# A change to a kernel

A Trainium2 kernel in raw Bass. Each change is traced through the code before it is run; then its result is given, and at the end why.

## The inputs

From the reference program:

~~~python
kernel_name = 'mk_flamingo_gated_d1_seqx_r4_f73c15'
~~~

The reference program's inputs, by name, type and shape:

~~~text
x: float32 [64, 128, 256]
ctx_768: float32 [64, 128, 192]
g_xattn: float32 [1]
g_ffn: float32 [1]
L0_xattn_wq: float32 [256, 256]
L0_xattn_bq: float32 [256]
L0_xattn_wk: float32 [192, 256]
L0_xattn_bk: float32 [256]
L0_xattn_wv: float32 [192, 256]
L0_xattn_bv: float32 [256]
L0_xattn_wo: float32 [256, 256]
L0_xattn_bo: float32 [256]
L0_ffn_router_w: float32 [32, 256]
L0_ffn_router_b: float32 [32]
L0_ffn_weights1: float32 [32, 256, 64]
L0_ffn_bias1: float32 [32, 64]
L0_ffn_weights2: float32 [32, 64, 256]
L0_ffn_bias2: float32 [32, 256]
~~~

## The kernel

This version passes the check below. Parts that the changes do not touch are left out, as marked.

~~~python
import concourse.bass as bass
from concourse import mybir
from concourse.alu_op_type import AluOpType as ALU
from contextlib import ExitStack
F32, F16, BF16 = mybir.dt.float32, mybir.dt.float16, mybir.dt.bfloat16
U32, I32 = mybir.dt.uint32, mybir.dt.int32
ACT = mybir.ActivationFunctionType
X = mybir.AxisListType.X
P = 128
BATCHES, D, DC = 64, 256, 192
HEADS, DH = 16, 16
E, H = 32, 64
# ... lines 13 to 15 left out
TOKENS = BATCHES * P
# ... lines 17 to 20 left out
CH = 4
# ... lines 22 to 27 left out
ROW = D + 4
REGION = TOKENS + 2 * P
PADS = (E // 2) * REGION
ROWS = PADS + P
TILES_PAD = P
TILES = TOKENS // P + E
PACK = 4
NG = 8
NT = 16
PAIRS = TILES // 2
NOBODY = 1 << 20
PADS_AT = 8
SLICE = E // GROUPS
class Group:
    def __init__(self, off):
        self.off = off
        self.par, self.tri = off % 2, off % 3
    def plus(self, d):
        return Group(self.off + d)
    def real(self):
        return 0 <= self.off < GROUPS
    def count(self, per, k=0):
        return self.off * per + k
    def halved(self, per, k=0):
        return (self.off // 2) * per + k
    def thirds(self, per, k=0):
        return (self.off // 3) * per + k
def wait(eng, sem, value):
    if isinstance(value, int) and value <= 0:
        return
    eng.wait_ge(sem, value)
def build(nc, x, ctx_t, g2, wq, bq, wk, bk, wv, bv, wo, bo, rw, rb, w1, b1, w2, b2, out):
    es = ExitStack()
    with es:
        def sb(name, shape, dt=F32):
            return es.enter_context(nc.sbuf_tensor(name, shape, dt))
        def pb(name):
            return es.enter_context(nc.psum_tensor(name, [P, 512], F32))
        def sem(name):
            return es.enter_context(nc.semaphore(name))
        q_image = nc.dram_tensor("q_image", [2, KT, 2, DH, HP, GT], F16, kind="Internal").ap()
        k_image = nc.dram_tensor("k_image", [2, KT, 2, DH, HP, GT], F16, kind="Internal").ap()
        rows = nc.dram_tensor("expert_rows", [ROWS, ROW], F32, kind="Internal").ap()
        ident = sb("ident", [P, P])
        tri = sb("tri", [P, P], BF16)
        ones = sb("ones", [P, P], BF16)
# ... lines 74 to 77 left out
        sign_e = sb("sign_e", [P, E])
        base_e = sb("base_e", [P, E])
        run = sb("run", [P, E])
# ... lines 81 to 98 left out
        pad = sb("pad", [P, ROW])
# ... lines 100 to 136 left out
        lg = sb("lg", [P, GB, E])
# ... lines 138 to 140 left out
        hot = sb("hot", [P, GB, E])
        hots = sb("hots", [P, GB, E], BF16)
        posn = sb("posn", [P, GB, E])
        pos = sb("pos", [P, GB])
        posi = sb("posi", [P, GB], U32)
        ids = sb("ids", [P, GB], I32)
        cnt = sb("cnt", [P, E])
        til = sb("til", [P, E])
        end = sb("end", [P, E])
        zero_e = sb("zero_e", [P, E])
        zero_ids = sb("zero_ids", [P, GB], I32)
        eps_c = sb("eps_c", [P, GB])
        minus = sb("minus", [P, GB])
        group_c = sb("group_c", [P, GB], I32)
        carry_p = sb("carry_p", [P, 8])
        carry_v = sb("carry_v", [P, 4])
        jcol = sb("jcol", [P, 1])
        iota_e = sb("iota_e", [P, E])
# ... lines 159 to 169 stand in the diff
        yr = xn2[:].rearrange("p (a u) n -> p a u n", a=2)
        ido = posn[:].rearrange("p b e -> p (b e)")[:, 0:NG].bitcast(U32)
        yo = [buf[:, 2 * u:2 * u + 2, :] for buf in (xin, xn) for u in range(2)]
        gn = (yin_flat.rearrange("p (a u n) -> p a u n", a=2, u=2),
              xres[:].rearrange("p (a u) n -> p a u n", a=2))
        gx = qs[:].rearrange("p a k t -> p (a k t)").rearrange("p (g a u k t) -> p g a u k t", g=2, a=2, u=2, k=KT)
        hs = ks[:].rearrange("p a k t -> p (a k t)")[:, 0:4 * P].rearrange("p (g u t) -> p g u t", g=2, u=2)
        S = [pb("S0"), pb("S1")]
        ST = [pb("ST0"), pb("ST1")]
        AV = [pb("AV0"), pb("AV1")]
        M = [pb("M0"), pb("M1")]
        names = """consts w_in w_in2 w_in3 bqk_in w_raw8 w_hi w_lo g_in tanh_done bias_in bv_wide bvwo_ready
        gb_a gb_done row_in pool_set av_set b2_w b2_hi b2_lo
        ln1_st ln1_mv ln1_sm xn_done y_hi y_t xt_ready xt_hi xt_lo q_ready q_hi q_lo k_ready k_hi k_lo
        v_ready v_done
        s_ready s_max mt_ready m_done st_ready exp_done av_ready av_out o_ready nrm_r nrm_done at_ready
# ... lines 186 to 192 stand in the diff
        y_in = [sem("y_in0"), sem("y_in1")]
        xr_in = [sem("xr_in0"), sem("xr_in1")]
        ew_in = sem("ew_in")
        q_out = sem("q_out")
        k_out = sem("k_out")
        stk = [sem("stk0"), sem("stk1"), sem("stk2")]
# ... lines 199 to 205 stand in the diff
        Q_AT = {4: 0, 5: 1}
        K_AT = {7: 0, 8: 1}
        ROUTE_AT = 3
        RANKS_AT = 11
        X2_AT = {12: 1, 14: 0}
        block = es.enter_context(nc.Block())
# ... lines 212 to 223 stand in the diff
        def tiles_schedule(fstep, lead):
            def pairs(p):
                def get(d):
                    j = p + d
                    return (j, j % 2, j % (NG // 2), j // (NG // 2)) if 0 <= j < PAIRS else None
                return get
            for p in range(-lead, PAIRS + 3):
                fstep(pairs(p))
        @block.sync
        def _(sp):
            def load_x(a):
                if not a.real():
                    return
                wait(sp, s_["xn_done"], a.count(1))
                sp.dma_start(xin[:, :, :],
                             x[a.count(GB):a.count(GB, GB), :, :].rearrange("b p n -> p b n")).then_inc(x_in[a.par], 16)
# ... lines 240 to 247 left out
            sp.dma_start(bo_b[:, :], bo.partition_broadcast(P)).then_inc(s_["bias_in"], 16)
            sp.dma_start(b2raw[:, 1, :], b1).then_inc(s_["bias_in"], 16)
            sp.dma_start(b2raw[:, 0, :], b2).then_inc(s_["bias_in"], 16)
            sp.dma_start(rw_raw[:, :, :], rw.rearrange("(t p) n -> p t n", p=P)).then_inc(s_["bias_in"], 16)
            sp.dma_start(rb_b[:, :], rb.partition_broadcast(P)).then_inc(s_["bias_in"], 16)
            sp.dma_start(wraw2[:, 2:4, :], wo.rearrange("(t p) n -> p t n", p=P)).then_inc(s_["w_in3"], 16)
            sp.wait_ge(s_["pool_set"], 1)
            sp.dma_start(rows[PADS:PADS + P, :], pad[:, :]).then_inc(pad_out, 16)
            for buf in range(3):
                for t in range(KT):
                    sp.dma_start(kstk[64 * t + STACK:64 * t + STACK + 1, buf, :, :],
                                 ms_row[:].unsqueeze(1).to_broadcast([1, HP, GT])).then_inc(s_["row_in"], 16)
            sp.wait_ge(s_["row_in"], 16 * 6)
            def send_max(n1):
                if n1.real():
                    wait(sp, s_["m_done"], n1.count(1, 1))
# ... lines 264 to 269 stand in the diff
                    load_x(s.plus(4))
                if a.real():
                    for t in range(KT):
                        wait(sp, s_["q_hi"], a.count(2, t + 1))
                        sp.dma_start(q_image[a.par, t, 1].rearrange("d j n -> j d n"), qs[:, 0, t, :]
                                     ).then_inc(q_out, 16)
                    for t in range(KT):
                        wait(sp, s_["q_lo"], a.count(2, t + 1))
                        sp.dma_start(q_image[a.par, t, 0].rearrange("d j n -> j d n"), qs[:, 1, t, :]
                                     ).then_inc(q_out, 16)
                    for t in range(KT):
                        wait(sp, s_["k_hi"], a.count(2, t + 1))
                        sp.dma_start(k_image[a.par, t, 0].rearrange("d j n -> j d n"), ks[:, 0, t, :]
                                     ).then_inc(k_out, 16)
                    for t in range(KT):
                        wait(sp, s_["k_lo"], a.count(2, t + 1))
# ... lines 286 to 291 left out
                    sp.dma_start(w2r[:, :], w2[:, p.count(SLICE * D):p.count(SLICE * D, SLICE * D)]).then_inc(ew_in, 16)
                send_max(n1)
                if a.real():
                    def stack(dst, src, first):
                        for t in range(KT):
                            rows_of = 64 * t
                            sp.dma_start(dst[rows_of:rows_of + DH], src[t, first]).then_inc(stk[a.tri], 16)
                            sp.dma_start(dst[rows_of + DH:rows_of + 3 * DH], src[t].rearrange("a d j n -> (a d) j n")
                                         ).then_inc(stk[a.tri], 16)
                    if g.real():
                        wait(sp, s_["st_ready"], g.count(CHUNKS, CHUNKS))
                    wait(sp, q_out, a.count(64, 64))
                    stack(qstk[:, a.tri, :, :], q_image[a.par], 1)
                    wait(sp, k_out, a.count(64, 64))
                    stack(kstk[:, a.tri, :, :], k_image[a.par], 0)
                if n1.real():
# ... lines 308 to 323 stand in the diff
                    for t in range(m, m + NG // 2):
# ... lines 325 to 335 stand in the diff
        @block.gpsimd
        def _(pool):
            g_ = nc.gpsimd
            def carry(site):
                return g_.tensor_tensor(carry_p[:, site:site + 1], zero_e[:, 0:1], zero_e[:, 0:1], ALU.add)
            g_.memset(ident[:], 0.0)
            g_.memset(tri[:], 1.0)
            g_.memset(ones[:], 1.0)
            g_.memset(ones16[:], 1.0)
            g_.memset(half[:], -0.5)
            g_.memset(zero_e[:], 0.0)
            g_.memset(eps_c[:], EPS)
            g_.memset(minus[:], -1.0)
            g_.memset(group_c[:], GT)
            g_.memset(zero_ids[:], 0)
            g_.memset(hots[:], 0.0)
            g_.iota(rank_e[:], pattern=[[-1, E]], base=E, channel_multiplier=0, allow_small_or_imprecise_dtypes=True)
            g_.iota(iota_e[:], pattern=[[1, E]], base=0, channel_multiplier=0, allow_small_or_imprecise_dtypes=True)
            g_.iota(jcol[:], pattern=[[0, 1]], base=0, channel_multiplier=1, allow_small_or_imprecise_dtypes=True)
            g_.iota(ids[:], pattern=[[P, GB]], base=-GT, channel_multiplier=1)
            g_.iota(base_e[:].rearrange("p (i o) -> p i o", o=2), pattern=[[REGION, E // 2], [REGION - 1, 2]],
                    base=0, channel_multiplier=0, allow_small_or_imprecise_dtypes=True)
            g_.iota(sign_e[:].rearrange("p (i o) -> p i o", o=2), pattern=[[0, E // 2], [-2, 2]],
                    base=1, channel_multiplier=0, allow_small_or_imprecise_dtypes=True)
            g_.memset(ms_row[:], MS)
            for n in range(PACK):
                g_.memset(places[:, :, n:n + 1], float(E ** n))
            g_.memset(v[:], 1.0)
            g_.memset(x2[:, :, :, D + 3:D + 4], 0.0)
            g_.memset(pad[:], 0.0).then_inc(s_["consts"], 1)
            pool.wait_ge(s_["consts"], 1)
            g_.memset(pad[:, D + 2:D + 3].bitcast(U32), NOBODY)
            g_.tensor_copy(run[:], base_e[:])
            g_.affine_select(out=tri[:], in_=tri[:], compare_op=ALU.is_gt, fill=0.0, base=0,
                             pattern=[[1, P]], channel_multiplier=-1)
            g_.affine_select(out=ident[:], in_=ident[:], compare_op=ALU.not_equal, fill=1.0, base=0,
                             pattern=[[1, P]], channel_multiplier=-1).then_inc(s_["pool_set"], 1)
            pool.wait_ge(s_["pool_set"], 1)
            def norm_scale(mv, st, ve, rs, nm, shift, k0):
                link = s_[st]
                g_.tensor_tensor(ve, mv[:, :, 1], eps_c[:], ALU.add).then_inc(link, 1)
# ... lines 377 to 379 left out
                g_.tensor_tensor(nm, mv[:, :, 0], rs, ALU.mult).then_inc(link, 1)
                wait(pool, link, k0(3))
                g_.tensor_tensor(shift, nm, minus[:], ALU.mult).then_inc(link, 1)
                wait(pool, link, k0(4))
            def step(s):
                nxt, a, n1, g, f, r = s.plus(4), s.plus(3), s.plus(1), s, s.plus(-1), s.plus(-2)
                if a.real():
# ... lines 387 to 390 left out
                    g_.tensor_tensor(ys[:, 0, :], yin[:, 0, :], zeros, ALU.add).then_inc(s_["y_t"], 1)
                    g_.tensor_tensor(ys[:, 2, :], yin[:, 1, :], zeros, ALU.add).then_inc(s_["y_t"], 1)
                    wait(pool, s_["y_t"], a.count(2, 2))
                    g_.tensor_tensor(ys[:, 1, :], yin[:, 0, :], ys[:, 0, :], ALU.subtract).then_inc(s_["y_hi"], 1)
# ... lines 395 to 398 left out
                    g_.tensor_tensor(ys[H:P, 2, :], yin[H:P, 1, :], ys[H:P, 2, :], ALU.subtract).then_inc(s_["y_hi"], 2)
                    wait(pool, s_["y_hi"], a.count(3, 3))
                if n1.real():
                    wait(pool, s_["ew_hi"], n1.count(2, 2))
                    o1, c1 = n1.count(SLICE * KT * P), SLICE * KT * P
                    g_.tensor_tensor(w1s[:, 1, o1:o1 + c1].rearrange("p (c u n) -> p c u n", u=2, n=H),
                                     w1r[:].rearrange("p (c n) -> p c n", n=H).unsqueeze(2).to_broadcast([P, SLICE * KT, 2, H]),
                                     w1s[:, 0, o1:o1 + c1].rearrange("p (c u n) -> p c u n", u=2, n=H),
                                     ALU.subtract).then_inc(s_["ew_lo"], 1)
                    o2, c2 = n1.count(SLICE * D), SLICE * D
                    g_.tensor_tensor(w2s[:, 1, o2:o2 + c2], w2r[:], w2s[:, 0, o2:o2 + c2],
                                     ALU.subtract).then_inc(s_["ew_lo"], 1)
                if f.real():
                    wait(pool, s_["ln2_mv"], f.count(GB, GB))
                    wait(pool, s_["ids_done"], f.count(2))
                    g_.tensor_tensor(ids[:], ids[:], group_c[:], ALU.add).then_inc(s_["ids_done"], 1)
                    norm_scale(mv2, "ln2_sm", ve2[:], x2[:, f.par, :, D], nm2[:], x2[:, f.par, :, D + 1], lambda k: f.count(4, k))
                    wait(pool, s_["ids_done"], f.count(2, 1))
                    g_.tensor_tensor(x2[:, f.par, :, D + 2].bitcast(I32), ids[:], zero_ids[:], ALU.add).then_inc(s_["ids_done"], 1)
                    wait(pool, s_["x2t_ready"], f.count(2))
                    carry(4 + s.par)
                    for b in range(GB):
                        last = g_.tensor_scalar(xn2[:, b, :], x2[:, f.par, b, 0:D], x2[:, f.par, b, D:D + 1],
                                                x2[:, f.par, b, D + 1:D + 2], ALU.mult, ALU.add)
                    last.then_inc(s_["xn2_done"], 1)
                if g.real():
                    wait(pool, xr_in[g.par], g.halved(16, 16))
                    if g.off == 0:
                        pool.wait_ge(s_["gb_done"], 1)
                    g_.tensor_tensor(xres[:, :, :], xres[:, :, :],
# ... lines 429 to 434 stand in the diff
                                              in_=x2[:, r.par, b, :], in_offset=None).then_inc(scat[r.par], 16)
                if nxt.real():
                    wait(pool, s_["ln1_mv"], nxt.count(GB, GB))
                    norm_scale(mv1, "ln1_sm", ve1[:], rs1[:], nm1[:], ve1[:], lambda k: nxt.count(4, k))
                    wait(pool, s_["xt_ready"], nxt.count(2))
                    carry(s.par)
                    for b in range(GB):
                        last = g_.tensor_scalar(xn[:, b, :], xin[:, b, :], rs1[:, b:b + 1], ve1[:, b:b + 1],
                                                ALU.mult, ALU.add)
                    last.then_inc(s_["xn_done"], 1)
            schedule(step)
            def two_tiles(n, lap):
                wait(pool, s_["f_carry"], lap * (NG // 2) + (n // 2 + 1))
                wait(pool, s_["f_out"], lap * (NG // 2) + (n // 2 + 1))
                carry(6).then_inc(s_["f_carry"], 1)
                for m in (n, n + 1):
                    g_.indirect_dma_start(out=out, out_offset=bass.IndirectOffsetOnAxis(ap=ido[:, m:m + 1], axis=0),
# ... lines 452 to 454 left out
            for lap in range(TILES // NG):
                for n in range(0, NG, 2):
                    two_tiles(n, lap)
        @block.scalar
        def _(act):
# ... lines 460 to 507 left out
            def max_row(n1):
# ... lines 509 to 512 left out
                a_.activation(mrow[:, :], M[1][0:HEADS, :], ACT.Copy, scale=-1.0 / MS).then_inc(s_["m_done"], 1)
# ... lines 514 to 523 left out
            def xt_hi(a, t):
                act.wait_ge(s_["xt_ready"], a.count(2, t + 1))
                wait(act, s_["y_ready"], a.count(2, -6))
                a_.copy(xt[:, 0, t, :], M[t][:]).then_inc(s_["xt_hi"], 1)
            def q_hi(a, t):
                act.wait_ge(s_["q_ready"], a.count(2, t + 1))
                wait(act, q_out, a.count(64))
                a_.activation(qs[:, 0, t, :], M[t][:], ACT.Identity, bias=bqk8[:, 0, t:t + 1]).then_inc(s_["q_hi"], 1)
            def k_hi(a, t):
                act.wait_ge(s_["k_ready"], a.count(2, t + 1))
                wait(act, k_out, a.count(64))
                a_.activation(ks[:, 0, t, :], M[t][:], ACT.Identity, bias=bqk8[:, 1, t:t + 1]).then_inc(s_["k_hi"], 1)
            def x2_whole(a, f, n, t):
# ... lines 537 to 540 left out
                a_.copy(x2t[:, 0, t, :], M[t][:]).then_inc(s_["x2t_hi"], 1)
            def step(s):
# ... lines 543 to 563 left out
                    if f.real():
                        act.wait_ge(s_["lg_ready"], f.count(1, 1))
                    for t in range(KT):
                        act.wait_ge(s_["at_ready"], g.count(2, t + 1))
                        a_.copy(at[:, 0, t, :], S[t][:]).then_inc(s_["at_hi"], 1)
                if a.real():
                    for t in range(2):
                        act.wait_ge(s_["v_ready"], a.count(2, t + 1))
                        wait(act, s_["av_ready"], a.count(CHUNKS, -2 * CHUNKS))
                        heads = 2 * HEADS * VW
                        vv = v[:, a.tri, t * heads:t * heads + heads].rearrange("p (h d) -> p h d", d=VW)[:, :, 0:DH]
                        a_.activation(vv, ST[t][:].rearrange("p (h d) -> p h d", d=DH), ACT.Copy,
                                      scale=1.0 / WS).then_inc(s_["v_done"], 1)
                if s.off == -3:
                    late_weights()
                if p.real():
# ... lines 580 to 589 stand in the diff
                wait(act, s_["f_t"], j + (-3))
                a_.activation(gn[j // 2 % 2][:, i, 1, :], gt[lap % 2][:, 2 * m + 1, 0:D], ACT.Identity,
                              bias=gt[lap % 2][:, 2 * m + 1, D + 1:D + 2], scale=gt[lap % 2][:, 2 * m + 1, D:D + 1]
                              ).then_inc(s_["f_norm1"], 1)
            def moved_hi(p):
                j, i, m, lap = p
                act.wait_ge(s_["f_t"], j + 1)
                wait(act, s_["f_h"], j + (-1))
                a_.copy(gx[:, i, 0, :, :, :], S[i][:].rearrange("p (u k t) -> p u k t", u=2, k=KT)).then_inc(s_["f_hi"], 1)
            def hidden_hi(p):
                j, i, m, lap = p
                act.wait_ge(s_["f_h"], j + 1)
                wait(act, s_["f_y"], j + (-1))
                a_.activation(hs[:, i, :, :], ST[i][:, 0:2 * P].rearrange("p (u t) -> p u t", u=2), ACT.Relu
                              ).then_inc(s_["f_hs"], 1)
            def relu_out(p):
                j, i, m, lap = p
                act.wait_ge(s_["f_y"], j + 1)
                wait(act, s_["f_out"], j + (-1))
# ... lines 609 to 617 left out
        def _(dve):
# ... lines 619 to 623 left out
            def early_weights():
                dve.wait_ge(s_["w_hi"], 2)
                v_.tensor_tensor(wq_s[:, 1, :, :], wraw[:, 0:2, :], wq_s[:, 0, :, :], ALU.subtract).then_inc(s_["w_lo"], 1)
                v_.tensor_tensor(wk_s[:, 1, :, :], wraw[:, 2:4, :], wk_s[:, 0, :, :], ALU.subtract).then_inc(s_["w_lo"], 1)
                dve.wait_ge(s_["w_hi"], 4)
                v_.tensor_tensor(wv_s[:, 1, :, :], wraw2[:, 0:2, :], wv_s[:, 0, :, :], ALU.subtract).then_inc(s_["w_lo"], 1)
                dve.wait_ge(s_["pool_set"], 1)
            def late_weights():
                dve.wait_ge(s_["b2_hi"], 2)
                for n in (E, 3 * E):
                    v_.tensor_tensor(b2hl[n:n + E, :, :], b2raw[n:n + E, :, :], b2hl[n:n + E, :, :], ALU.subtract).then_inc(s_["b2_lo"], 1)
                v_.tensor_tensor(etmp[:, 0:2, :], ident[:, 0:2 * E].rearrange("p (a e) -> p a e", e=E),
                                 ident[:, 2 * E:4 * E].rearrange("p (a e) -> p a e", e=E), ALU.add).then_inc(s_["b2_lo"], 1)
                dve.wait_ge(s_["b2_lo"], 3)
                v_.tensor_tensor(pick16[:], etmp[:, 0, :], etmp[:, 1, :], ALU.add).then_inc(s_["b2_lo"], 1)
                v_.tensor_tensor(rw_s[:, 1, :, :], rw_raw[:], rw_s[:, 0, :, :], ALU.subtract).then_inc(s_["w_lo"], 1)
                dve.wait_ge(s_["bvwo_ready"], 1)
                v_.tensor_tensor(gbias[:], AV[0][:, 0:D], bo_b[:], ALU.add).then_inc(s_["gb_a"], 1)
                dve.wait_ge(s_["gb_a"], 1)
                dve.wait_ge(s_["tanh_done"], 1)
                v_.tensor_scalar(gbias[:], gbias[:], tg[:, 0:1], None, ALU.mult).then_inc(s_["gb_done"], 1)
                dve.wait_ge(s_["w_hi"], 7)
                v_.tensor_tensor(wo_s[:, 1, :, :], wraw2[:, 2:4, :], wo_s[:, 0, :, :], ALU.subtract).then_inc(s_["w_lo"], 1)
# ... lines 647 to 666 left out
            def rank_post(r, n):
                link = s_["rk_link"]
                if n == 0:
                    dve.wait_ge(s_["rk_ready"], r.count(1, 1))
                    v_.tensor_tensor(posn[:], M[0][:, 0:GB * E].rearrange("p (b e) -> p b e", b=GB),
                                     run[:].unsqueeze(1).to_broadcast([P, GB, E]), ALU.add).then_inc(link, 1)
                    dve.wait_ge(link, r.count(3, 1))
                    v_.tensor_tensor(run[:], M[0][:, GB * E:GB * E + E], run[:], ALU.add).then_inc(s_["rk_read"], 1)
                    v_.tensor_tensor(posn[:], posn[:], hot[:], ALU.mult).then_inc(link, 1)
# ... lines 676 to 685 left out
            def lo_part(dst, src, hi, ready, n, done, bias=None):
                dve.wait_ge(s_[ready], n)
                if bias is None:
                    v_.tensor_tensor(dst, src, hi, ALU.subtract).then_inc(s_[done], 1)
                else:
                    v_.scalar_tensor_tensor(out=dst, in0=src, scalar=bias, in1=hi, op0=ALU.add,
                                            op1=ALU.subtract).then_inc(s_[done], 1)
            def logits(f):
                dve.wait_ge(s_["lg_ready"], f.count(1, 1))
                v_.scalar_tensor_tensor(out=lg[:], in0=M[0][:, 0:GB * E].rearrange("p (b e) -> p b e", b=GB), scalar=1.0 / WS,
                                        in1=rb_b[:].unsqueeze(1).to_broadcast([P, GB, E]), op0=ALU.mult, op1=ALU.add
                                        ).then_inc(s_["lg_done"], 1)
            def route(r, n):
                link = s_["route"]
                ranks_e = rank_e[:].unsqueeze(1).to_broadcast([P, GB, E])
                if n == 0:
                    dve.wait_ge(s_["lg_done"], r.count(1, 1))
                    v_.reduce_max(lmax[:], lg[:], X).then_inc(link, 1)
                if n == 1:
                    dve.wait_ge(link, r.count(5, 1))
                    v_.tensor_tensor(pick[:], lg[:], lmax[:].unsqueeze(2).to_broadcast([P, GB, E]), ALU.is_ge).then_inc(link, 1)
                if n == 2:
                    dve.wait_ge(link, r.count(5, 2))
                    v_.tensor_tensor(pick[:], pick[:], ranks_e, ALU.mult).then_inc(link, 1)
# ... lines 710 to 712 left out
                if n == 4:
                    dve.wait_ge(link, r.count(5, 4))
                    v_.tensor_tensor(hot[:], ranks_e, first[:].unsqueeze(2).to_broadcast([P, GB, E]),
                                     ALU.is_equal).then_inc(link, 1)
                if n == 5:
                    dve.wait_ge(link, r.count(5, 5))
                    v_.tensor_tensor(hots[:], hot[:], sign_e[:].unsqueeze(1).to_broadcast([P, GB, E]), ALU.mult
                                     ).then_inc(s_["hot_done"], 1)
            def step(s):
                nxt, a, n1, g, f, r = s.plus(4), s.plus(3), s.plus(1), s, s.plus(-1), s.plus(-2)
                for c in range(CHUNKS):
# ... lines 724 to 732 left out
                    if a.real() and c - 1 in XN_AT:
                        t = XN_AT[c - 1]
                        lo_part(xt[:, 1, t, :], M[t][:], xt[:, 0, t, :], "xt_hi", a.count(2, t + 1), "xt_lo")
                    if a.real() and c - 1 in Q_AT:
                        t = Q_AT[c - 1]
                        lo_part(qs[:, 1, t, :], M[t][:], qs[:, 0, t, :], "q_hi", a.count(2, t + 1), "q_lo", bqk8[:, 0, t:t + 1])
                    if a.real() and c - 1 in K_AT:
                        t = K_AT[c - 1]
                        lo_part(ks[:, 1, t, :], M[t][:], ks[:, 0, t, :], "k_hi", a.count(2, t + 1), "k_lo", bqk8[:, 1, t:t + 1])
# ... lines 742 to 745 left out
                    if f.real() and c - 1 in X2_AT:
                        t = X2_AT[c - 1]
                        lo_part(x2t[:, 1, t, :], M[t][:], x2t[:, 0, t, :], "x2t_hi", f.count(2, 2 - t), "x2t_lo")
                if nxt.real() and n1.real():
                    next_stats(nxt)
                if s.off == -4:
                    next_stats(nxt)
                    early_weights()
                if s.off == -3:
                    late_weights()
                if g.real():
                    banks = [bank[:].rearrange("p (h d) -> p h d", d=32) for bank in (S[0], S[1], AV[0], AV[1])]
                    for part in ((0, 1, 2), (3,)):
# ... lines 759 to 761 left out
                        for b in part:
                            dve.wait_ge(s_["nrm_r"], g.count(4, b + 1))
                            v_.tensor_tensor(an[:, b, :].rearrange("p (h d) -> p h d", d=DH), banks[b][:, :, 0:DH],
                                             rec[:, b, :].unsqueeze(2).to_broadcast([P, HEADS, DH]), ALU.mult
# ... lines 766 to 771 left out
                if g.real():
# ... lines 773 to 776 left out
                    for t in range(2):
                        dve.wait_ge(s_["y_ready"], g.count(2, t + 1))
                        v_.scalar_tensor_tensor(out=x2[:, g.par, 2 * t:2 * t + 2, 0:D],
                                                in0=M[t][:].rearrange("p (b n) -> p b n", b=2), scalar=1.0 / WS,
                                                in1=xres[:, 2 * t:2 * t + 2, :], op0=ALU.mult, op1=ALU.add
                                                ).then_inc(s_["x2_done"], 1)
                if g.real():
                    dve.wait_ge(s_["x2_done"], g.count(2, 2))
            schedule(step)
            link, n = s_["t_link"], [0]
            def then(ins):
                n[0] += 1
                ins.then_inc(link, 1)
                dve.wait_ge(link, n[0])
            def floored(dst, src, add):
                then(v_.tensor_scalar(dst, src, float(add), 1.0 / P, ALU.add, ALU.mult))
# ... lines 793 to 804 stand in the diff
            then(v_.reduce_sum(eidx[:, 0:1], ecmp[:], X))
            then(v_.tensor_scalar(ehot[:], iota_e[:], eidx[:, 0:1], None, ALU.is_equal))
            then(v_.tensor_tensor(etmp[:, 3, :], end[:], til[:], ALU.subtract))
            then(v_.tensor_tensor(etmp[:, 0, :], etmp[:, 3, :], ehot[:], ALU.mult))
            then(v_.tensor_scalar(etmp[:, 3, :], sign_e[:], -1.0, (P - 1) / 2.0, ALU.add, ALU.mult))
# ... lines 810 to 818 stand in the diff
            v_.tensor_scalar(eidx[:, 0:1], eidx[:, 0:1], float(E - 1), None, ALU.min).then_inc(s_["t_cols"], 1)
            dve.wait_ge(s_["t_tr"], 1)
            then(v_.tensor_copy(trow[:, 1, :], M[0][0:1, P:2 * P]))
            packed = pick[0:1].rearrange("p b e -> p (b e)").rearrange("p (w n) -> p w n", n=PACK)
# ... lines 823 to 828 stand in the diff
                wait(dve, s_["f_t"], j + (-3))
                v_.tensor_scalar(gn[j // 2 % 2][:, i, 0, :], gt[lap % 2][:, 2 * m, 0:D], gt[lap % 2][:, 2 * m, D:D + 1],
                                 gt[lap % 2][:, 2 * m, D + 1:D + 2], ALU.mult, ALU.add).then_inc(s_["f_norm"], 1)
            def moved_lo(p):
                j, i, m, lap = p
                dve.wait_ge(s_["f_hi"], j + 1)
                v_.tensor_tensor(gx[:, i, 1, :, :, :], S[i][:].rearrange("p (u k t) -> p u k t", u=2, k=KT),
                                 gx[:, i, 0, :, :, :], ALU.subtract).then_inc(s_["f_lo"], 1)
            def hidden_lo(p):
                j, i, m, lap = p
                dve.wait_ge(s_["f_hs"], j + 1)
                v_.scalar_tensor_tensor(out=hs[H:P, i, :, :], in0=ST[i][H:P, 0:2 * P].rearrange("p (u t) -> p u t", u=2),
                                        scalar=0.0, in1=hs[H:P, i, :, :], op0=ALU.max, op1=ALU.subtract
                                        ).then_inc(s_["f_hlo"], 1)
            def finish(p):
                j, i, m, lap = p
                dve.wait_ge(s_["f_yr"], j + 1)
                for u in range(2):
# ... lines 847 to 853 stand in the diff
                    if p is not None:
                        stage(p)
            tiles_schedule(fstep, lead=2)
        @block.tensor
        def _(pe):
            t_ = nc.tensor
            pe.wait_ge(s_["pool_set"], 1)
            pe.wait_ge(s_["w_lo"], 3)
            def late_weights():
                pe.wait_ge(s_["av_set"], 1)
                pe.wait_ge(s_["bv_wide"], 1)
                pe.wait_ge(s_["w_in3"], 16)
                for t in range(KT):
                    last = t_.matmul(AV[0][:, 0:D], bvb[:, t, :], wraw2[:, 2 + t, :], start=(t == 0), stop=(t == KT - 1))
                last.then_inc(s_["bvwo_ready"], 1)
            def scores_wait(n1, c):
# ... lines 870 to 881 left out
            def score_pairs(n1, g, c):
# ... lines 883 to 889 left out
                for i in range(CH):
                    cols = slice(i * P, (i + 1) * P)
                    if n1.real():
                        row, hp = 64 * (cs // 2), CH * (cs % 2) + i
                        last = t_.matmul(S[(c + 1) % 2][:, cols], qstk[row:row + STACK, n1.tri, hp, tok],
                                         kstk[row:row + STACK, n1.tri, hp, tok], start=True, stop=True)
                        if i == CH - 1:
                            last.then_inc(s_["s_ready"], 1)
                    if g.real():
                        row, hp = 64 * (ct // 2), CH * (ct % 2) + i
                        last = t_.matmul(ST[c % 2][:, cols], kstk[row:row + STACK + 1, g.tri, hp, tok],
                                         qstk[row:row + STACK + 1, g.tri, hp, tok], start=True, stop=True)
                        if i == CH - 1:
                            last.then_inc(s_["st_ready"], 1)
            def times_v(g, c):
# ... lines 905 to 911 left out
                for i in range(CH):
                    h = (b * HEADS + CH * cc + i) * VW
                    last = t_.matmul(AV[b % 2][32 * i:32 * i + VW, cc * P:(cc + 1) * P], v[:, g.tri, h:h + VW],
                                     pt[:, c % NPT, i * P:(i + 1) * P], start=True, stop=True)
                last.then_inc(s_["av_ready"], 1)
            def max_t(n1, a, f):
# ... lines 918 to 922 left out
                for b in range(GB):
                    last = t_.transpose(M[1][0:HEADS, b * P:(b + 1) * P], mx[:, b, :], ident[:])
                last.then_inc(s_["mt_ready"], 1)
            def normed_t(a, n1, f, t):
                if t == 0:
                    pe.wait_ge(s_["xn_done"], a.count(1, 1))
                wait(pe, s_["k_lo"], a.count(2, t - 1) if a.off > 0 else 0)
# ... lines 930 to 933 left out
                for b in range(GB):
                    last = t_.transpose(M[t][:, b * P:(b + 1) * P], xn[:, b, t * P:(t + 1) * P], ident[:])
                last.then_inc(s_["xt_ready"], 1)
            def queries(a, m):
                pe.wait_ge(s_["xt_lo"], a.count(2, 2))
                split_matmul(M[m][:], [(wq_s[:, i, t, m * P:(m + 1) * P], xt[:, j, t, :])
                                       for t in range(KT) for i, j in THREE]).then_inc(s_["q_ready"], 1)
            def keys(a, m):
# ... lines 942 to 945 left out
                split_matmul(M[m][:], [(wk_s[:, i, t, col], ys[:, j, :]) for i, t, j in
                                       ((0, 0, 0), (1, 0, 0), (0, 0, 1), (0, 1, 2), (1, 1, 2))]
                             ).then_inc(s_["k_ready"], 1)
            def x2_t(a, f, r, t):
# ... lines 950 to 957 left out
                for b in range(GB):
                    last = t_.transpose(M[t][:, b * P:(b + 1) * P], xn2[:, b, t * P:(t + 1) * P], ident[:])
                last.then_inc(s_["x2t_ready"], 1)
            def ranks(r, a):
# ... lines 962 to 966 left out
                t_.matmul(M[0][:, 0:GB * E], tri[:], oh, start=True, stop=False)
                for b in range(1, GB):
                    last_b = b == GB - 1
                    t_.matmul(M[0][:, b * E:GB * E], ones[:], oh[:, 0:(GB - b) * E], start=False, stop=last_b)
                for b in range(GB):
                    last = t_.matmul(M[0][:, GB * E:GB * E + E], ones[:], oh[:, b * E:(b + 1) * E],
# ... lines 973 to 976 left out
            def split_matmul(bank, pairs):
                for n, (w, m) in enumerate(pairs):
                    last = t_.matmul(bank, w, m, start=(n == 0), stop=(n == len(pairs) - 1))
                return last
            THREE = ((0, 0), (1, 0), (0, 1))
            def step(s):
# ... lines 983 to 998 left out
                def heads_back(b):
                    pe.wait_ge(s_["av_out"], g.count(4, b + 1))
                    bank = (S[0], S[1], AV[0], AV[1])[b]
                    for cc in range(4):
                        last = t_.transpose(bank[:, cc * P:(cc + 1) * P], ot[:, b, cc * P:(cc + 1) * P], ident[:])
# ... lines 1004 to 1018 left out
                if s.off == -2:
# ... lines 1020 to 1032 left out
                if f.real():
                    pe.wait_ge(s_["x2t_lo"], f.count(2, 2))
                    for b in range(GB):
                        tok = slice(b * P, (b + 1) * P)
                        last = split_matmul(M[0][:, b * E:(b + 1) * E],
                                            [(x2t[:, i, t, tok], rw_s[:, j, t, :]) for t in range(KT) for i, j in THREE])
                    last.then_inc(s_["lg_ready"], 1)
                if g.real():
                    pe.wait_ge(s_["nrm_done"], g.count(4, 4))
                    for t in range(KT):
                        for b in range(GB):
                            last = t_.transpose(S[t][:, b * P:(b + 1) * P], an[:, b, t * P:(t + 1) * P], ident[:])
# ... lines 1045 to 1047 left out
                if s.off == -3:
                    late_weights()
                if g.real():
# ... lines 1051 to 1053 left out
                        pe.wait_ge(s_["k_lo"], a.count(2, 2))
                    if n1.real():
                        pe.wait_ge(s_["m_done"], n1.count(1, 1))
                    for t in range(KT):
                        pe.wait_ge(s_["at_lo"], g.count(2, t + 1))
                        for b in range(GB):
                            tok = slice(b * P, (b + 1) * P)
                            for n, (i, j) in enumerate(THREE):
                                last = t_.matmul(M[b // 2][:, (b % 2) * D:(b % 2) * D + D], at[:, i, t, tok], wo_s[:, j, t, :],
                                                 start=(t == 0 and n == 0 and b % 2 == 0),
                                                 stop=(t == KT - 1 and n == 2 and b % 2 == 1))
                            if t == KT - 1 and b % 2:
                                last.then_inc(s_["y_ready"], 1)
            schedule(step)
            pe.wait_ge(s_["t_cols"], 1)
# ... lines 1069 to 1079 stand in the diff
                    one[t] = pe.snap((words[t // PACK] >> (5 * (t % PACK))) & (E - 1))
                    held[t] = pe.snap(one[t] * D)
            def moved(p):
                j, i, m, lap = p
                pe.wait_ge(s_["f_norm"], j + 1)
                wait(pe, s_["f_lo"], j + (-1))
                for u in range(2):
                    if u:
                        pe.wait_ge(s_["f_norm1"], j + 1)
                    for k in range(KT):
                        col = u * D + k * P
                        last = t_.transpose(S[i][:, col:col + P], gn[j // 2 % 2][:, i, u, k * P:(k + 1) * P], ident[:])
                last.then_inc(s_["f_t"], 1)
            def hidden(p):
                j, i, m, lap = p
                pe.wait_ge(s_["f_lo"], j + 1)
                wait(pe, s_["f_hlo"], j + (-1))
                for u in range(2):
                    e = held[2 * j + u]
                    bank = ST[i][:, u * P:(u + 1) * P]
                    t_.matmul(bank, b2hl[:, 1, 0:P], pick16[:, bass.ds(one[2 * j + u], 1)].to_broadcast([P, P]), start=True, stop=False)
                    for n in range(KT * 3):
                        k, (w, x_) = n // 3, THREE[n % 3]
                        last = t_.matmul(bank, w1s[:, w, bass.ds(e + k * P, P)], gx[:, i, x_, u, k, :],
                                         start=False, stop=(n == KT * 3 - 1))
                last.then_inc(s_["f_h"], 1)
            def output(p):
                j, i, m, lap = p
                pe.wait_ge(s_["f_hlo"], j + 1)
                wait(pe, s_["f_yr"], j + (-1))
                for u in range(2):
                    cols = bass.ds(held[2 * j + u], D)
                    bank = AV[i][:, u * D:(u + 1) * D]
                    t_.matmul(bank, pick16[:, bass.ds(one[2 * j + u], 1)].to_broadcast([P, P]), b2hl[:, 0, :], start=True, stop=False)
                    t_.matmul(bank, hs[:, i, u, :], w2s[:, 0, cols], start=False, stop=False)
                    last = t_.matmul(bank, hs[:, i, u, :], w2s[:, 1, cols], start=False, stop=True)
                last.then_inc(s_["f_y"], 1)
# ... lines 1117 to 1125 stand in the diff
                    hidden(p1)
                if p2 is not None:
                    output(p2)
            tiles_schedule(fstep, lead=0)
def kernel(x, ctx_768, g_xattn, g_ffn, L0_xattn_wq, L0_xattn_bq, L0_xattn_wk, L0_xattn_bk, L0_xattn_wv, L0_xattn_bv,
           L0_xattn_wo, L0_xattn_bo, L0_ffn_router_w, L0_ffn_router_b, L0_ffn_weights1, L0_ffn_bias1,
           L0_ffn_weights2, L0_ffn_bias2):
    import numpy as np
    import concourse.bacc as bacc
    from concourse.bass_utils import run_bass_kernel_spmd
    def arr(a):
        return np.ascontiguousarray(np.asarray(a))
    def tail_twice(a):
        a = np.asarray(a)
        return np.ascontiguousarray(np.concatenate([a, a[P:DC]], axis=0))
    def twice(a):
# ... lines 1142 to 1169 left out
~~~

## The check

Each version is built for the chip and then run in the instruction-level simulator with its race detector on. The run must end, and the outputs must be finite and agree with the reference within bounds. A version can fail by a data race, a semaphore race, a deadlock, NaN or inf, wrong values, a read of memory that it has not written, or a refusal by the build. The simulator fills memory that was never written with NaN and refuses most reads of bytes that still belong to an earlier tile.

## Change 1, to the kernel above

~~~diff
--- before.py
+++ after.py
@@ -159,11 +159,13 @@
         ecmp = sb("ecmp", [P, E])
         eidx = sb("eidx", [P, 2])
         ehot = sb("ehot", [P, E])
-        etmp = sb("etmp", [P, 4, E])
-        ered = sb("ered", [P, 4])
+        etmp = sb("etmp", [P, 5, E])
+        ered = sb("ered", [P, 5])
+        place = sb("place", [P, 3])
+        diag = sb("diag", [P, 2, P], BF16)
+        again = sb("again", [P, P], U32)
         places = sb("places", [1, TILES_PAD // PACK, PACK])
         trow = w1r[0:1, 0:2 * P].bitcast(U32).rearrange("p (a b) -> p a b", a=2)
-        prow = sb("prow", [1, E], U32)
         yin_flat = yin[:].rearrange("p a n -> p (a n)")
         gt = (x2[:].rearrange("p a b n -> p (a b) n"),
               v[:].rearrange("p a n -> p (a n)")[:, 0:NG * ROW].rearrange("p (b n) -> p b n", b=NG))
@@ -186,7 +188,7 @@
         at_hi at_lo xb_done y_ready x2_done ln2_st ln2_mv ln2_sm xn2_done x2t_ready x2t_hi x2t_lo
         lg_ready lg_done route hot_done rk_ready rk_read rk_link pos_done ids_done
         ew_r8 ew_hi ew_lo
-        t_link p_rows t_cols t_tr t_rows
+        t_link t_diag t_wide t_cols t_tr t_rows
         f_norm f_norm1 f_t f_hi f_lo f_h f_hs f_hlo f_y f_yr f_out f_carry""".split()
         s_ = {n: sem(n) for n in names}
         x_in = [sem("x_in0"), sem("x_in1")]
@@ -199,7 +201,7 @@
         m_in = [sem("m_in0"), sem("m_in1")]
         scat = [sem("scat0"), sem("scat1")]
         pad_out = sem("pad_out")
-        pads_done = [sem(f"pads_done{n}") for n in range(E // PADS_AT)]
+        pads_done = sem("pads_done")
         t_in = [sem(f"t_in{n}") for n in range(NT)]
         t_out = [sem(f"t_out{n}") for n in range(NG)]
         XN_AT = {0: 0, 1: 1}
@@ -212,12 +214,6 @@
         def schedule(step):
             for n in range(-4, GROUPS + 2):
                 step(Group(n))
-        def pad_rows(eng, k):
-            for e in range(PADS_AT * k, PADS_AT * k + PADS_AT, PADS_AT // 2):
-                ends = nc.values_load_multi_w_load_instructions(prow[0:1, e:e + PADS_AT // 2], engines=[eng.engine],
-                                                                min_val=0, max_val=PADS)[1]
-                for r in ends:
-                    eng.dma_start(rows[bass.ds(r, P), :], pad[:, :]).then_inc(pads_done[k], 16)
         def load_row(eng, row, first, n, top):
             return nc.values_load_multi_w_load_instructions(trow[0:1, row, bass.ds(first, n)], engines=[eng.engine],
                                                             min_val=0, max_val=top)[1]
@@ -264,6 +260,10 @@
                     for half in range(2):
                         sp.dma_start(qstk[64 * half + STACK:64 * half + STACK + 1, n1.tri, :, :],
                                      mrow[HP * half:HP * half + HP, :]).then_inc(m_in[n1.par], 16)
+            def first_rows(k):
+                for e in range(PADS_AT * k, PADS_AT * k + PADS_AT):
+                    row = (e // 2) * REGION + (REGION - P) * (e % 2)
+                    sp.dma_start(rows[row:row + P, :], pad[:, :]).then_inc(pads_done, 16)
             def step(s):
                 a, p, n1, g = s.plus(3), s.plus(2), s.plus(1), s
                 if s.off > -4:
@@ -308,16 +308,13 @@
                     wait(sp, s_["x2_done"], n1.count(2))
                     sp.dma_start(xres[:, :, :],
                                  x[n1.count(GB):n1.count(GB, GB), :, :].rearrange("b p n -> p b n")).then_inc(xr_in[n1.par], 16)
+                if -2 <= s.off < E // PADS_AT - 2:
+                    first_rows(s.off + 2)
             schedule(step)
-            def pads_landed(k):
-                sp.wait_ge(pads_done[k], 16 * PADS_AT)
-            sp.wait_ge(s_["p_rows"], 1)
+            sp.wait_ge(s_["t_rows"], 1)
             sp.wait_ge(pad_out, 16)
-            pad_rows(sp, 0)
-            sp.wait_ge(s_["t_rows"], 1)
             wait(sp, scat[0], 16 * GB * GROUPS // 2)
             wait(sp, scat[1], 16 * GB * GROUPS // 2)
-            pads_landed(0)
             def tiles_of(k):
                 for m in range(k * NG, k * NG + NG, NG // 2):
                     first = load_row(sp, 1, m, NG // 2, PADS)
@@ -325,11 +322,7 @@
                         wait(sp, s_["f_out"], t // 2 + 1 - NT // 2)
                         sp.dma_start(gt[t % NT // NG][:, t % NG, :], rows[bass.ds(first[t - m], P), :]
                                      ).then_inc(t_in[t % NT], 16)
-            tiles_of(0)
-            pad_rows(sp, 3)
-            for k in range(1, TILES // NG):
-                if k < E // PADS_AT:
-                    pads_landed(k)
+            for k in range(TILES // NG):
                 tiles_of(k)
             for n in range(NG):
                 wait(sp, t_out[n], 16 * TILES // NG)
@@ -429,6 +422,8 @@
                                      gbias[:].unsqueeze(1).to_broadcast([P, GB, D]), ALU.add).then_inc(s_["xb_done"], 1)
                 if r.real():
                     wait(pool, s_["pos_done"], r.count(1, 1))
+                    if r.off == 0:
+                        pool.wait_ge(pads_done, 16 * E)
                     carry(2 + s.par)
                     for b in range(GB):
                         g_.indirect_dma_start(out=rows[:, :], out_offset=bass.IndirectOffsetOnAxis(ap=posi[:, b:b + 1], axis=0),
@@ -580,10 +575,6 @@
                     expert_raw(p)
                     expert_hi(p)
             schedule(step)
-            act.wait_ge(s_["p_rows"], 1)
-            act.wait_ge(pad_out, 16)
-            pad_rows(act, 1)
-            pad_rows(act, 2)
             def normed(p):
                 j, i, m, lap = p
                 act.wait_ge(t_in[(2 * j + 1) % NT], (2 * j + 1) // NT * 16 + 16)
@@ -793,12 +784,9 @@
                 then(v_.tensor_scalar(dst, dst, -0.498, 8388608.0, ALU.add, ALU.add))
                 then(v_.tensor_scalar(dst, dst, 8388608.0, 1.0, ALU.subtract, ALU.max))
             dve.wait_ge(s_["rk_read"], GROUPS)
-            then(v_.tensor_scalar(etmp[:, 0, :], sign_e[:], -1.0, (P - 1) / 2.0, ALU.add, ALU.mult))
-            then(v_.tensor_tensor(etmp[:, 1, :], etmp[:, 0, :], run[:], ALU.add))
-            v_.tensor_copy(prow[:], etmp[0:1, 1, :]).then_inc(s_["p_rows"], 1)
-            dve.wait_ge(s_["p_rows"], 1)
             then(v_.tensor_tensor(cnt[:], run[:], base_e[:], ALU.subtract))
             then(v_.tensor_tensor(cnt[:], cnt[:], sign_e[:], ALU.mult))
+            v_.tensor_scalar(etmp[:, 4, :], cnt[:], float(P), 0.0, ALU.subtract, ALU.max)
             floored(til[:], cnt[:], P - 1)
             then(v_.tensor_tensor_scan(end[:], til[:], zero_e[:], 0.0, ALU.add, ALU.add))
             then(v_.tensor_scalar(ecmp[:], end[:], jcol[:, 0:1], None, ALU.is_le))
@@ -810,9 +798,13 @@
             then(v_.tensor_tensor(etmp[:, 3, :], etmp[:, 3, :], base_e[:], ALU.add))
             then(v_.tensor_tensor(etmp[:, 1, :], etmp[:, 3, :], ehot[:], ALU.mult))
             then(v_.tensor_tensor(etmp[:, 2, :], sign_e[:], ehot[:], ALU.mult))
+            then(v_.tensor_tensor(etmp[:, 4, :], etmp[:, 4, :], ehot[:], ALU.mult))
             then(v_.tensor_copy(etmp[:, 3, :], ehot[:]))
             then(v_.reduce_sum(ered[:], etmp[:], X))
             then(v_.tensor_scalar(eidx[:, 1:2], jcol[:], ered[:, 0:1], float(P), ALU.subtract, ALU.mult))
+            then(v_.tensor_copy(place[:, 0:1], eidx[:, 1:2]))
+            then(v_.tensor_scalar(eidx[:, 1:2], eidx[:, 1:2], ered[:, 4:5], None, ALU.min))
+            v_.tensor_tensor(place[:, 1:2], place[:, 0:1], eidx[:, 1:2], ALU.subtract)
             then(v_.tensor_scalar(eidx[:, 1:2], eidx[:, 1:2], ered[:, 2:3], ered[:, 1:2], ALU.mult, ALU.add))
             then(v_.tensor_scalar(ered[:, 3:4], ered[:, 3:4], -float(PADS), float(PADS), ALU.mult, ALU.add))
             then(v_.tensor_tensor(eidx[:, 1:2], eidx[:, 1:2], ered[:, 3:4], ALU.add))
@@ -823,6 +815,15 @@
             then(v_.tensor_tensor(packed, M[0][0:1, 0:P].rearrange("p (w n) -> p w n", n=PACK), places[:], ALU.mult))
             then(v_.reduce_sum(ecmp[0:1, 0:TILES_PAD // PACK], packed, X))
             v_.tensor_copy(trow[:, 0, 0:TILES_PAD // PACK], ecmp[0:1, 0:TILES_PAD // PACK]).then_inc(s_["t_rows"], 1)
+            then(v_.tensor_scalar(place[:, 1:2], place[:, 1:2], -(P - 1) / 2.0, None, ALU.add))
+            then(v_.tensor_scalar(place[:, 2:3], jcol[:], -(P - 1) / 2.0, None, ALU.add))
+            then(v_.tensor_scalar(diag[:, 0, :], ident[:], ered[:, 2:3], None, ALU.mult))
+            v_.tensor_scalar(diag[:, 1, :], ident[:], place[:, 1:2], None, ALU.mult).then_inc(s_["t_diag"], 1)
+            dve.wait_ge(s_["t_wide"], 1)
+            early, late = lg[:].rearrange("p b e -> p (b e)"), hot[:].rearrange("p b e -> p (b e)")
+            then(v_.tensor_scalar(early, M[1][:, 0:P], place[:, 2:3], None, ALU.mult))
+            then(v_.tensor_tensor(late, early, M[1][:, P:2 * P], ALU.is_lt))
+            then(v_.tensor_scalar(again[:], late, float(NOBODY), None, ALU.mult))
             def normed(p):
                 j, i, m, lap = p
                 dve.wait_ge(t_in[2 * j % NT], 2 * j // NT * 16 + 16)
@@ -847,7 +848,8 @@
                     wait(dve, t_out[2 * m + u], lap * 16)
                 v_.scalar_tensor_tensor(out=yo[m], in0=yr[:, i, :, :], scalar=tg[:, 1:2], in1=gt[lap % 2][:, 2 * m:2 * m + 2, 0:D],
                                         op0=ALU.mult, op1=ALU.add)
-                v_.tensor_copy(ido[:, 2 * m:2 * m + 2], gt[lap % 2][:, 2 * m:2 * m + 2, D + 2].bitcast(U32)).then_inc(s_["f_out"], 1)
+                v_.tensor_tensor(ido[:, 2 * m:2 * m + 2], gt[lap % 2][:, 2 * m:2 * m + 2, D + 2].bitcast(U32),
+                                 again[:, 2 * j:2 * j + 2], ALU.bitwise_or).then_inc(s_["f_out"], 1)
             def fstep(at_):
                 for d, stage in ((0, moved_lo), (-1, hidden_lo), (2, normed), (-3, finish)):
                     p = at_(d)
@@ -1069,11 +1071,15 @@
             for n in range(2):
                 last = t_.transpose(M[0][0:1, n * P:(n + 1) * P], eidx[:, n:n + 1], ident[:])
             last.then_inc(s_["t_tr"], 1)
+            pe.wait_ge(s_["t_diag"], 1)
+            t_.matmul(M[1][:, 0:2 * P], ones[:], diag[:].rearrange("p a n -> p (a n)"), start=True, stop=True
+                      ).then_inc(s_["t_wide"], 1)
             pe.wait_ge(s_["t_rows"], 1)
             pe.wait_ge(s_["ew_lo"], 2 * GROUPS)
             pe.wait_ge(s_["ew_hi"], 2 * GROUPS)
             pe.wait_ge(s_["b2_lo"], 4)
-            words, held, one = {}, {}, {}
+            held, one = {}, {}
+            words = load_row(pe, 0, 0, TILES // PACK, E ** PACK - 1)
             def experts(j):
                 for u in range(2):
                     t = 2 * j + u
@@ -1117,9 +1123,6 @@
             def fstep(at_):
                 p0, p1, p2 = at_(0), at_(-1), at_(-2)
                 if p0 is not None:
-                    if p0[0] % 4 == 0:
-                        for n, word in enumerate(load_row(pe, 0, p0[0] // 2, 2, E ** PACK - 1)):
-                            words[p0[0] // 2 + n] = word
                     moved(p0)
                     experts(p0[0])
                 if p1 is not None:
~~~

### Trace

1. Hunks in order.
- Tables: `etmp` and `ered` grow to 5 slots. `place` [P,3], `diag` [P,2,P] BF16 and `again` [P,P] U32 are new; `prow` goes.
- Semaphores: `p_rows` goes, `t_diag` and `t_wide` come, and `pads_done` becomes one semaphore.
- `pad_rows` is removed with its register loads.
- SP: `first_rows(k)` writes static pad rows at steps -2 to 1. The tail loses the `p_rows` and `pads_done` waits, and all laps run in one loop.
- Pool: waits for `pads_done` >= 16*E before the first scatter.
- ACT: loses its waits on `p_rows` and `pad_out` and its pad DMAs.
- DVE: drops the `prow` computation, clamps tile starts, builds `diag`, then `again`. `finish` ORs ids with `again`.
- PE: one matmul into `M[1][:, 0:2P]`; all 24 packed words are loaded at once.

2. Placement of the pads. REGION = 8192 + 256 = 8448. Even expert 2i starts at i*8448 and ascends. `base_e` for the odd one is i*8448 + 8447, with sign -1. `row = (e // 2) * REGION + (REGION - P) * (e % 2)` gives i*8448 to +127 for even, and i*8448+8320 to +8447 for odd. These are the first 128 positions of each expert. An even expert's rows end at offset 8191 at most, below 8320. An odd expert's lowest offset is 256, above 127. No pad block meets another expert's rows.

3. Count and deadlock. `-2 <= s.off < 2` runs k = 0, 1, 2, 3 with 8 DMAs each: 32 * 16 = 512 = 16 * E. Only the full total is awaited, so mixing completions does no harm under the Trainium skill's page on DMA. Pool waits at r.off == 0, step 2. Could SP be unable to finish step 1? Its printed waits there include `xn_done` >= 5 (Pool's nxt = 4, at step 0), `x2_done` >= 4 (group 1, DVE step 1), and q and k parts of group 4, whose `y_hi` comes in Pool step 1. None needs Pool step 2, so no cycle shows.

4. Order of DRAM writes and reads. `pad` is complete before SP passes `pool_set`, which also covers the old PADS DMA. Scatters follow `pool.wait_ge(pads_done, 16 * E)`. SP reads rows after waiting for the totals of `scat[0]` and `scat[1]`, which come from DMAs issued after that Pool wait, so pad rows are ordered before the gathers. The PADS block is covered by `pad_out`.

5. Clamped starts. `etmp[:, 4]` = max(cnt - 128, 0), masked by `ehot`, becomes `ered[:, 4]`. With cnt = 300 there are 3 tiles with raw offsets 0, 128, 256; clamped to 172 they are 0, 128, 172. The excess `place[:, 1]` is 0, 0, 84. With cnt = 50 the start is 0 and rows 50 to 127 are pads. With cnt = 0, `floored` has a max with 1.0, so one tile reads 128 pad rows. When cnt >= 128 every row read is real. For an odd expert the start is base - 127 - offset; with cnt = 300 and offset 172 this is base - 299, exactly the last row written.

6. Unused tiles. `ehot` is all zero, so every `ered` slot is 0, the clamped offset is 0, and `ered[:, 3]` becomes PADS. The start is PADS, as needed. Their excess is 128j, so the mask is all set, harmless over NOBODY.

7. The mask. Ones transposed times a diagonal matrix spreads diagonal entry n down column n, so `M[1][p, n]` is the sign of tile n and `M[1][p, P+n]` is excess - 63.5. `early` = sign * (p - 63.5); `late` tests less-than. Even: p < excess. Odd: 63.5 - p < excess - 63.5, that is 127 - p < excess, and tile row p holds rank offset + 127 - p. Both mark exactly the ranks covered by earlier tiles. Does BF16 spoil it? Used excesses are 0 to 127, so entries are half-integers within 63.5, at most 7 significant bits: exact. Large entries only belong to unused tiles.

8. Ids. `again` is 0 or 1048576, exact through fp32. `ido`, the bitcast `gt` column and `again` are all U32, and the Trainium skill's DVE operand page says OR passes raw bits. A masked id is at least 2^20, like NOBODY. The bound on the output DMA lies in left-out lines, but NOBODY already depends on it. For j = 47 the slice is 94:96, inside 128.

9. DVE neighbours. The `etmp[:, 4]` write carries no semaphore, nor does the `place[:, 1:2]` subtraction. Could their readers be stale? Several later DVE instructions with awaited completions stand before each reader, and the queue is strict FIFO. The next instruction after the subtraction overwrites `eidx[:, 1:2]`, which the subtraction reads. Is that write early? The Trainium skill's VectorE page has the next op start only once the pipe is empty after the last input is consumed, so the read precedes the write. Its stale case is read-after-write. `place[:, 0:1]` is itself awaited. All other dependent steps use `then`.

10. Reused buffers. `lg` and `hot` are [P, 4, 32] F32, flattened to 128 columns. Their printed readers are DVE route and rank instructions, finished before. `posn` is separate from them, and `packed` uses `pick`. `again` is awaited before `finish`.

11. `M[1]`. The last users are the x2 transposes of group 15, copied by ACT and then read by DVE for `x2t_lo`, which waits for `x2t_hi`. DVE later raises `t_diag`, which PE awaits, so no reader remains. DVE reads `M[1]` only after `t_wide`, and PE's tail uses S, ST and AV. The matmul is 256 columns, both operands BF16, in one bank. Each DVE instruction takes one PSUM tensor. PE order `t_tr`, `t_diag`, `t_wide`, `t_rows` matches DVE order `t_tr`, `t_rows`, `t_diag`, `t_wide`: before its pair loop DVE never waits for PE beyond `t_wide`, so it closes.

12. Removed waits. ACT now meets `t_in` first, raised by SP's gathers after `t_rows` and both `scat` totals. `t_rows` comes later on DVE than `p_rows` did, so ACT is held at least as late. SP still holds the pad and scatter waits before writing `x2` and `v` through `gt`.

13. PE registers. `words` now keeps 24 values live, together with about 12 `one` and `held` values over three pairs. Indices t // 4 run 0 to 23, and `trow[:, 0, 0:32]` is written before `t_rows`, so the data are valid. Is there room for about 36 registers? The Trainium skill does not give the register count, and the printed lines show no limit exceeded. This stays as a residual risk of a build refusal.

14. SBUF grows by 128 + 4 + 12 + 512 + 512 - 128 = 1040 bytes per partition. The total cannot be formed from the printed lines.

15. Weighing. No fault was found. The riskiest new access is the scatter over pre-padded rows, closed by `pool.wait_ge(pads_done, 16 * E)`. The overlapping tiles are closed by `again` ORed into the ids. The remaining doubt is register room on PE, SBUF space, and the unawaited overwrite of `eidx`. The forecast is that the version passes.

Verdict before the run: it passes the check (chance of passing: 80 in 100).

### Result

The version passed the check.

## Why change 1 passed

A near version failed with a data race:

~~~text
RaceCondition: Single-core race (core 0)
WRITE(out) without proper synchronization with prior op WRITE(out) that updates t_out1 to 16, but this WRITE only waited on t_out1 >= 0. Both are SDMA packets (numbered per (queue, engine) ring, over the whole run, in the order their producers registered them): prior is packet #65 on SWDGE queue 0 (qPoolDynamic) engine 7; current is packet #66 on SWDGE queue 0 (qPoolDynamic) engine 0: different SDMA engines of one queue, and nothing but a waited semaphore orders packets across engines. Remedy: wait the earlier DMA's semaphore before issuing the later one, or keep every packet of one destinatio [cut]
[cut]
~~~

From that version to this one:

~~~diff
--- before.py
+++ after.py
@@ -162,4 +162,7 @@
         etmp = sb("etmp", [P, 5, E])
         ered = sb("ered", [P, 5])
+        place = sb("place", [P, 3])
+        diag = sb("diag", [P, 2, P], BF16)
+        again = sb("again", [P, P], U32)
         places = sb("places", [1, TILES_PAD // PACK, PACK])
         trow = w1r[0:1, 0:2 * P].bitcast(U32).rearrange("p (a b) -> p a b", a=2)
@@ -186,5 +189,5 @@
         lg_ready lg_done route hot_done rk_ready rk_read rk_link pos_done ids_done
         ew_r8 ew_hi ew_lo
-        t_link t_cols t_tr t_rows
+        t_link t_diag t_wide t_cols t_tr t_rows
         f_norm f_norm1 f_t f_hi f_lo f_h f_hs f_hlo f_y f_yr f_out f_carry""".split()
         s_ = {n: sem(n) for n in names}
@@ -800,5 +803,7 @@
             then(v_.reduce_sum(ered[:], etmp[:], X))
             then(v_.tensor_scalar(eidx[:, 1:2], jcol[:], ered[:, 0:1], float(P), ALU.subtract, ALU.mult))
+            then(v_.tensor_copy(place[:, 0:1], eidx[:, 1:2]))
             then(v_.tensor_scalar(eidx[:, 1:2], eidx[:, 1:2], ered[:, 4:5], None, ALU.min))
+            v_.tensor_tensor(place[:, 1:2], place[:, 0:1], eidx[:, 1:2], ALU.subtract)
             then(v_.tensor_scalar(eidx[:, 1:2], eidx[:, 1:2], ered[:, 2:3], ered[:, 1:2], ALU.mult, ALU.add))
             then(v_.tensor_scalar(ered[:, 3:4], ered[:, 3:4], -float(PADS), float(PADS), ALU.mult, ALU.add))
@@ -811,4 +816,13 @@
             then(v_.reduce_sum(ecmp[0:1, 0:TILES_PAD // PACK], packed, X))
             v_.tensor_copy(trow[:, 0, 0:TILES_PAD // PACK], ecmp[0:1, 0:TILES_PAD // PACK]).then_inc(s_["t_rows"], 1)
+            then(v_.tensor_scalar(place[:, 1:2], place[:, 1:2], -(P - 1) / 2.0, None, ALU.add))
+            then(v_.tensor_scalar(place[:, 2:3], jcol[:], -(P - 1) / 2.0, None, ALU.add))
+            then(v_.tensor_scalar(diag[:, 0, :], ident[:], ered[:, 2:3], None, ALU.mult))
+            v_.tensor_scalar(diag[:, 1, :], ident[:], place[:, 1:2], None, ALU.mult).then_inc(s_["t_diag"], 1)
+            dve.wait_ge(s_["t_wide"], 1)
+            early, late = lg[:].rearrange("p b e -> p (b e)"), hot[:].rearrange("p b e -> p (b e)")
+            then(v_.tensor_scalar(early, M[1][:, 0:P], place[:, 2:3], None, ALU.mult))
+            then(v_.tensor_tensor(late, early, M[1][:, P:2 * P], ALU.is_lt))
+            then(v_.tensor_scalar(again[:], late, float(NOBODY), None, ALU.mult))
             def normed(p):
                 j, i, m, lap = p
@@ -835,5 +849,6 @@
                 v_.scalar_tensor_tensor(out=yo[m], in0=yr[:, i, :, :], scalar=tg[:, 1:2], in1=gt[lap % 2][:, 2 * m:2 * m + 2, 0:D],
                                         op0=ALU.mult, op1=ALU.add)
-                v_.tensor_copy(ido[:, 2 * m:2 * m + 2], gt[lap % 2][:, 2 * m:2 * m + 2, D + 2].bitcast(U32)).then_inc(s_["f_out"], 1)
+                v_.tensor_tensor(ido[:, 2 * m:2 * m + 2], gt[lap % 2][:, 2 * m:2 * m + 2, D + 2].bitcast(U32),
+                                 again[:, 2 * j:2 * j + 2], ALU.bitwise_or).then_inc(s_["f_out"], 1)
             def fstep(at_):
                 for d, stage in ((0, moved_lo), (-1, hidden_lo), (2, normed), (-3, finish)):
@@ -1057,4 +1072,7 @@
                 last = t_.transpose(M[0][0:1, n * P:(n + 1) * P], eidx[:, n:n + 1], ident[:])
             last.then_inc(s_["t_tr"], 1)
+            pe.wait_ge(s_["t_diag"], 1)
+            t_.matmul(M[1][:, 0:2 * P], ones[:], diag[:].rearrange("p a n -> p (a n)"), start=True, stop=True
+                      ).then_inc(s_["t_wide"], 1)
             pe.wait_ge(s_["t_rows"], 1)
             pe.wait_ge(s_["ew_lo"], 2 * GROUPS)
~~~

The riskiest spot is the clamped tile start. An expert whose count exceeds 128 and is not a multiple of 128 has a last tile that reaches back over rows of the tile before it. With 300 rows the starts are 0, 128 and 172, so 84 ranks are gathered twice. Both tiles would send those rows to the same `out` rows by indirect DMAs on the Pool queue, and no wait orders those two DMAs.

The near version clamps the start but has no mask: its `finish` copies the ids with `v_.tensor_copy(ido[:, ...` . Its message reports two WRITEs of `out`. The prior one updates `t_out1` to 16 and the current one waited only for `t_out1 >= 0`. Likely these are neighbouring tiles of one expert. The rule comes from the message and the Trainium skill's DMA page: nothing but a completion semaphore orders packets on different SDMA engines.

This version records the excess in `place[:, 1:2]` and spreads sign and excess over the partitions by the `diag` matmul. It then forms `again` and ORs it into the ids: `again[:, 2 * j:2 * j + 2], ALU.bitwise_or`. Each doubled rank gets an id of at least 1048576, as the pad rows do, so only the earlier tile writes it. How the output DMA drops such ids is in left-out lines.

The trace in hindsight. The forecast was right. Steps 5, 7 and 8 decided it: 256 - 172 = 84 doubled ranks, masked exactly for both signs, with ids raised past 2^20. One reason is too strong: step 9 has the next Vector instruction start only once the pipe is empty, but the same skill page adds that a next instruction which is not held starts earlier, and this pair, all on operands that start at partition 0, is not held by that page's model. The other steps hold. The trace did not say that unmasked doubles would be two unordered writes of `out`, and step 15 ranked the scatter over pad rows above them. The pass settles step 13's doubt about 24 `words` registers plus about 12 others, and the space doubt of step 14 (1040 bytes net, recounted), for the build. It leaves step 9's unawaited overwrite of `eidx[:, 1:2]` accepted by the simulator; a chip was not run. Step 8 rested on left-out lines for the drop of large ids, and step 13 on an unknown register count.

To carry over. When tile starts are clamped so that tiles overlap, check that each overlapped row is scattered by only one tile, or that a completion wait orders the two scatters; verify the mask at the clamp for both ascending and descending layouts.
